# A change to a kernel

A Trainium2 kernel in raw Bass. Each change is traced through the code before it is run; then its result is given, and at the end why.

## The inputs

The reference program's inputs, by name, type and shape:

~~~text
x: float32 [3125, 128]
src: int32 [53125]
dst: int32 [53125]
edge_attr_128: float32 [53125, 128]
edge_attr_64: float32 [53125, 64]
L0_gnn_w1: float32 [320, 128]
L0_gnn_b1: float32 [128]
L0_gnn_w2: float32 [128, 128]
L0_gnn_b2: float32 [128]
L0_gnn_wg: float32 [320, 128]
L0_gnn_bg: float32 [128]
L0_gnn_wu: float32 [256, 128]
L0_gnn_bu: float32 [128]
L1_gnn_W_neigh: float32 [128, 128]
L1_gnn_W_self: float32 [128, 128]
L1_gnn_b_self: float32 [128]
L2_gnn_W1: float32 [128, 128]
L2_gnn_a1s: float32 [128]
L2_gnn_a1d: float32 [128]
L2_gnn_We1: float32 [128, 128]
L2_gnn_ae1: float32 [128]
L2_gnn_b1: float32 [128]
L2_gnn_W2: float32 [128, 128]
L2_gnn_a2s: float32 [128]
L2_gnn_a2d: float32 [128]
L2_gnn_We2: float32 [128, 128]
L2_gnn_ae2: float32 [128]
L2_gnn_b2: float32 [128]
L3_gnn_W_l0: float32 [128, 128]
L3_gnn_b_l0: float32 [128]
L3_gnn_W_r0: float32 [128, 128]
L3_gnn_gamma0: float32 [128]
L3_gnn_beta0: float32 [128]
L3_gnn_W_l1: float32 [128, 128]
L3_gnn_b_l1: float32 [128]
L3_gnn_W_r1: float32 [128, 128]
L3_gnn_gamma1: float32 [128]
L3_gnn_beta1: float32 [128]
~~~

## The kernel

This version passes the check below. Parts that the changes do not touch are left out, as marked.

~~~python
from contextlib import ExitStack, contextmanager, nullcontext
import concourse.bass as bass
from concourse import mybir
ALU = mybir.AluOpType
ACT = mybir.ActivationFunctionType
AX = mybir.AxisListType.X
F32 = mybir.dt.float32
BF16 = mybir.dt.bfloat16
F8 = mybir.dt.float8e4
F16 = mybir.dt.float16
I32 = mybir.dt.int32
P = 128
# ... lines 13 to 18 left out
WP, WA, WB, OFF = 20, 12, 16, 4
# ... lines 20 to 26 left out
def build_program(nc, a, out):
# ... lines 28 to 106 left out
    def cut_blocks(sizes, widths, places):
        return [(sum(sizes[:k]), size, widths[k], places[k]) for k, size in enumerate(sizes)]
# ... lines 109 to 111 left out
    LAST = len(M_BLOCKS)
# ... lines 113 to 132 left out
    DONE = [3 * k + 2 for k in range(LEAP)] + [NT - 2, NT]
    CHUNK = [slice(t0, t1) for t0, t1 in zip([0] + DONE, DONE)]
    assert len(DONE) == LAST
    FAR = [NB * PAIRS, NSB * ATP, NB * J - 1, NB * PAIRS - 1, 2 * LAST, 2 * LAST, LAST - 1]
    too_far = flat_of(cur)[0:1, 1024:1024 + sum(FAR)]
# ... lines 138 to 170 left out
    def prologue():
        with phase("pro") as (tmp, sem):
# ... lines 173 to 181 left out
            origin_f, place_f = tmp("origin_f", [1, 2, LAST]), tmp("place_f", [1, sum(FAR[0:2])])
# ... lines 183 to 198 left out
            with nc.Block() as block:
                @block.vector
                def _(dve):
# ... lines 202 to 294 left out
                    counted("most", dve.tensor_reduce(mrel1[:, :], T_B[0:1, 0:NB], AX, ALU.max))
                    after_("same0")
                    counted("pen_f", dve.tensor_scalar(pen_f[:, :], same_f[:, :], -1.0, BIG, ALU.add, ALU.mult))
                    after_("most")
# ... lines 299 to 313 left out
                def _(pool):
# ... lines 315 to 332 left out
                    for kind, (blocks, used, origins, places) in enumerate(((M_BLOCKS, SBP, origin_m, place_m), (A_BLOCKS, ATP, origin_a, place_a))):
                        here = slice(sum(FAR[0:kind]), sum(FAR[0:kind + 1]))
                        at_f, far = [held[:, here].rearrange("a (s c) -> a s c", c=used) for held in (place_f, too_far)]
                        ends = too_far[:, sum(FAR[0:4 + kind]):sum(FAR[0:5 + kind])].rearrange("a (e k) -> a e k", e=2)
                        for rows, k0, c0 in ((slice(0, LEAP), 0, 0), (slice(LEAP, NSB), LEAP, 0), (slice(LEAP, NSB), LEAP + 1, blocks[LEAP][1])):
                            _, size, width, put = blocks[k0]
                            n, most = rows.stop - rows.start, float(put + width - WP)
# ... lines 340 to 345 left out
                            link(pool.tensor_scalar(far[:, rows, c0:c0 + size], to, put - most, None, ALU.add))
                            link(pool.tensor_scalar(to, to, float(put), most, ALU.add, ALU.min))
                        link(pool.tensor_copy(origins[:, :], origin_f[:, kind, :]))
                        link(pool.tensor_copy(places[:, :], place_f[:, here]))
                    again = too_far[:, sum(FAR[0:2]):sum(FAR[0:3])]
                    link(pool.tensor_tensor(again, first_row[:, 0:NB * J - 1], first_row[:, 1:NB * J], ALU.subtract))
                    link(pool.tensor_scalar(again, again, 1.0, None, ALU.add))
                    gaps = too_far[:, sum(FAR[0:3]):sum(FAR[0:4])]
                    link(pool.tensor_tensor(gaps, pairs[:, 1:NB * PAIRS], pairs[:, 0:NB * PAIRS - 1], ALU.subtract))
                    link(pool.tensor_scalar(gaps, gaps, float(-WP), None, ALU.add))
                    early = too_far[:, sum(FAR[0:6]):sum(FAR)]
# ... lines 357 to 362 left out
                def _(sp):
# ... lines 364 to 382 left out
                    for g in range(NG):
                        rows = slice(cut(g).start * P, cut(g).stop * P)
                        sp.wait_ge(p_ready, -(-tiles_to(g) // 2))
                        sp.dma_start(by_tile(p_tab[rows, :]), both[:, cut(g), 0:2 * P]).then_inc(stored, 16)
                        sp.wait_ge(q_ready, -(-tiles_to(g) // 2))
# ... lines 388 to 492 left out
    def tiles_to(g):
        return GROUPS[g][-1] + 1
# ... lines 495 to 499 left out
        def link(ins):
            ins.then_inc(s, 1)
            count[0] += 1
            engine.wait_ge(s, count[0])
# ... lines 504 to 545 left out
    def update(name, gate=False):
        with phase(name) as (sb, sem):
# ... lines 548 to 560 left out
            with nc.Block() as block:
# ... lines 562 to 578 left out
                def _(pe):
                    if gate:
                        turn_aux(pe, 1, turned)
                    for g in range(NG):
                        reach(pe, summed, tiles_to(g - ZB) if g >= ZB else 0)
# ... lines 584 to 598 left out
                def _(act):
# ... lines 600 to 610 left out
                    for g in range(NG):
# ... lines 612 to 618 left out
                        if gate:
                            act.wait_ge(summed, tiles_to(g))
# ... lines 621 to 628 left out
                def _(dve):
# ... lines 630 to 636 left out
                    def measure(g):
                        if gate:
                            dve.wait_ge(gated, 2 * g + 2)
                        else:
                            dve.wait_ge(summed, tiles_to(g))
# ... lines 642 to 680 left out
    def loaded_starts(engine, frm, most=N):
        _, values = nc.values_load_multi_w_load_instructions(
            frm, engines=[engine], min_val=0, max_val=most,
# ... lines 684 to 1165 left out
    def attention_pass(l, table, rows, rows_in):
        with phase(f"attention{l}") as (sb, sem):
# ... lines 1168 to 1196 left out
            def joined_by(n):
                return n + 1 - sum(block[0] <= n for block in A_BLOCKS)
# ... lines 1199 to 1449 left out
    def mean_build(name, table, x_from, w_self, w_neigh, b):
        with phase(name) as (sb, sem):
# ... lines 1452 to 1457 left out
            most, flag = sb("most", [1, 1]), sb("flag", [1, 1], I32)
# ... lines 1459 to 1486 left out
            def pe_before(b):
                return b // SB_BATCHES * len(BY_PE) + sum(i < b % SB_BATCHES for i in BY_PE)
            def own_before(b):
                return b // SB_BATCHES * len(OWN) + sum(i < b % SB_BATCHES for i in OWN)
# ... lines 1491 to 1503 left out
            with nc.Block() as block:
# ... lines 1505 to 1548 left out
                def _(act):
# ... lines 1550 to 1558 left out
                    def copy_counts(n, values):
                        act.wait_ge(counted, n + 1)
                        if opens(M_BLOCKS, n):
                            act.wait_ge(cleared, sum(block[0] <= n for block in M_BLOCKS))
# ... lines 1563 to 1620 left out
                                if k == 0:
                                    pe.wait_ge(cast0, NG)
                                    pe.wait_ge(cast1, NG)
                                    pe.wait_ge(rest1, NG)
                                if k == 1:
                                    pe.wait_ge(self_taken, NG)
                            mm = pe.matmul(BANKS_D[k % 2][:, 0:width], xs[:, m // 3, m % 3, :], counts[:, home(first) % TABS, m // 3, at:at + width],
                                           start=(m == 0), stop=(m == 3 * NT - 1), skip_group_check=True)
                            if m == 3 * NT - 1:
                                mm.then_inc(applied, 1)
                    def turn_ea(n):
                        b = pe_batch(n)
                        pe.wait_ge(ea_in[b // LB % (ER // LB)], 16 * (b // ER + 1 + (2 if b // LB * LB + LB == NB else 0)))
                        reach(pe, eaT_ready, n)
                        for j in range(J):
                            mm = pe.transpose(EAT[:, j * P:(j + 1) * P], ea128[:, b % ER, j, :], ident[:, :])
                        mm.then_inc(ea_turned, 1)
                    def make_ae(n):
                        pe.wait_ge(eaT_ready, n + 1)
                        if n == AE_COUNT:
                            pe.wait_ge(ae_taken, 1)
                        b = pe_batch(n) % HALF
                        for j in range(J):
                            at = b * J + j
                            mm = pe.matmul(AE[:, at:at + HALF * J + 1:HALF * J], eaT[:, n % 2, j * P:(j + 1) * P], ae_v[:, :], start=True, stop=True)
                        mm.then_inc(ae_made, 1)
                    for k, w, size, n in block_steps(M_BLOCKS):
                        if n in SELF:
                            turn_self(pe, SELF[n])
                        if n is not None and n - 2 in SELF:
                            multiply_self(pe, SELF[n - 2])
                        if n is not None:
                            for at in pe_due(n):
                                turn_ea(at)
                                if at > 0:
                                    make_ae(at - 1)
                            count(n)
                        if k >= 1:
                            apply(k - 1, share(3 * NT, w, size))
                        if n == NDD - 1:
                            make_ae(NSB * len(BY_PE) - 1)
                    pe.wait_ge(flagged, 1)
                    with only_when(pe) as R:
                        fall_pe(pe, R)
                @block.vector
                def _(dve):
                    link = chain(dve, v)
                    def make_lo(n):
                        b, k = n // PAIRS, n % PAIRS
                        reach(dve, counted, n - LR + 2)
                        dve.tensor_tensor(lo[:, n % LR, :, :], lo_iota[:, :].rearrange("p (a n) -> p a n", a=1).broadcast_to([P, 2, P]),
                                          src_lo[:, b, 2 * k:2 * k + 2].rearrange("p (j n) -> p j n", n=1).broadcast_to([P, 2, P]),
                                          ALU.is_equal).then_inc(lo_ready, 1)
                    def make_wide(n):
                        b, k = n // PAIRS, n % PAIRS
                        reach(dve, counted, n - WR + 1)
                        dve.tensor_scalar(wide_a[:, n % WR, :], code_iota[:, 0:NT * WA], code[:, b, 2 * k:2 * k + 1], None, ALU.is_equal)
                        dve.tensor_scalar(wide_b[:, n % WR, :], code_iota[:, :], code[:, b, 2 * k + 1:2 * k + 2], None, ALU.is_equal).then_inc(wide_ready, 1)
                    def make_onto(b):
                        reach(dve, counted, PAIRS * (b - XR) + PAIRS + 1)
                        dve.tensor_tensor(onto[:, b % XR, :, :], lo_iota[:, 1:NT + 1].rearrange("p (a n) -> p a n", a=1).broadcast_to([P, PAIRS, NT]),
                                          next_code[:, b, :].rearrange("p (j n) -> p j n", n=1).broadcast_to([P, PAIRS, NT]),
                                          ALU.is_equal).then_inc(onto_ready, 1)
                    def sum_own(n):
                        b = own_batch(n)
                        dve.wait_ge(ea_in[b // LB % (ER // LB)], 16 * (b // ER + 1 + (2 if b // LB * LB + LB == NB else 0)))
                        reach(dve, own_ready, n - 1)
                        for l in range(2):
                            for j in range(J):
                                ins = dve.scalar_tensor_tensor(out=prod[:, n % 2, l, j, :], in0=ea128[:, b % ER, j, :], scalar=1.0, in1=ae_w[:, l, :],
                                                               op0=ALU.mult, op1=ALU.mult, accum_out=ae[:, l, b, j:j + 1])
                        ins.then_inc(own_ready, 1)
                    def add_dense(k):
                        width = M_BLOCKS[k][2]
                        start = dve.value_load(origin_m[0:1, k:k + 1], min_val=0, max_val=NODES - width)
                        to = acc[:, bass.ds(start, width)]
                        dve.wait_ge(applied, k + 1)
                        if k == 0:
                            dve.wait_ge(acc_clear, 1)
                        reach(dve, added, k)
# ... lines 1701 to 1707 stand in the diff
                    dve.memset(zero[:, :], 0.0).then_inc(nothing, 1)
                    AHEAD = 3
                    for n in range(AHEAD):
                        make_lo(n)
                        make_wide(n)
                    make_onto(0)
                    make_onto(1)
                    for k, w, size, n in block_steps(M_BLOCKS):
                        if n is not None and n + AHEAD < NDD:
                            make_lo(n + AHEAD)
                            make_wide(n + AHEAD)
                            if (n + AHEAD) % PAIRS == 0 and (n + AHEAD) // PAIRS > 1:
                                make_onto((n + AHEAD) // PAIRS)
                        if n is not None:
                            for at in own_due(n):
                                sum_own(at)
                        if n is not None and n - 1 in SPLIT_AT:
                            rest(dve, *SPLIT_AT[n - 1])
                        if n is not None and n - 3 in SELF:
                            dve.wait_ge(rest1, SELF[n - 3] + 1)
                            take_self(dve, SELF[n - 3])
                        if n == FLAG_AT:
                            look_for_general()
                        if k >= 2 and w == 3:
                            add_dense(k - 2)
                    add_dense(LAST - 1)
                    dve.wait_ge(own_ready, NOWN)
                    dve.wait_ge(added, LAST)
                    dve.wait_ge(flagged, 1)
                    with only_when(dve) as R:
                        fall_dve(dve, R)
    def norm_chunks(name, sb, sem, x):
        stats, mean, dif = sb(f"{name}_stats", [P, NT, 6]), sb(f"{name}_mean", [P, NT]), sb(f"{name}_dif", [P, NT])
        var, rstd, shift = sb(f"{name}_var", [P, NT]), sb(f"{name}_rstd", [P, NT]), sb(f"{name}_shift", [P, NT])
        counted, var_ready = sem(f"{name}_counted"), sem(f"{name}_var_ready")
        root_ready, rstd_ready, done_ = sem(f"{name}_root_ready"), sem(f"{name}_rstd_ready"), sem(f"{name}_normed")
        def measure(dve, link, n, c):
            k = CHUNK[c]
            for t in range(k.start, k.stop):
                dve.bn_stats(stats[:, t, :], x[:, t, :]).then_inc(counted, 1)
            dve.wait_ge(counted, n * NT + k.stop)
            link(dve.tensor_tensor(mean[:, k], stats[:, k, 1], stats[:, k, 4], ALU.add))
            link(dve.tensor_tensor(dif[:, k], stats[:, k, 1], stats[:, k, 4], ALU.subtract))
            link(dve.tensor_tensor(var[:, k], stats[:, k, 2], stats[:, k, 5], ALU.add))
            link(dve.tensor_scalar(mean[:, k], mean[:, k], 0.5, None, ALU.mult))
            link(dve.tensor_tensor(dif[:, k], dif[:, k], dif[:, k], ALU.mult))
            link(dve.tensor_scalar(dif[:, k], dif[:, k], 0.25, EPS, ALU.mult, ALU.add))
            dve.scalar_tensor_tensor(out=var[:, k], in0=var[:, k], scalar=1.0 / P, in1=dif[:, k],
                                     op0=ALU.mult, op1=ALU.add).then_inc(var_ready, 1)
        def root(act, n, c):
            act.wait_ge(var_ready, n * LAST + c + 1)
            act.activation(dif[:, CHUNK[c]], var[:, CHUNK[c]], ACT.Sqrt).then_inc(root_ready, 1)
        def deviation(dve, link, n, c):
            k = CHUNK[c]
            dve.wait_ge(root_ready, n * LAST + c + 1)
            link(dve.reciprocal(rstd[:, k], dif[:, k]))
            link(dve.tensor_tensor(dif[:, k], rstd[:, k], rstd[:, k], ALU.mult))
            link(dve.tensor_tensor(dif[:, k], dif[:, k], var[:, k], ALU.mult))
            link(dve.tensor_scalar(dif[:, k], dif[:, k], -0.5, 1.5, ALU.mult, ALU.add))
            link(dve.tensor_tensor(rstd[:, k], rstd[:, k], dif[:, k], ALU.mult))
            dve.scalar_tensor_tensor(out=shift[:, k], in0=mean[:, k], scalar=-1.0, in1=rstd[:, k],
                                     op0=ALU.mult, op1=ALU.mult).then_inc(rstd_ready, 1)
        def normalise(act, n, c):
            act.wait_ge(rstd_ready, n * LAST + c + 1)
            for t in range(CHUNK[c].start, CHUNK[c].stop):
                act.activation(x[:, t, :], x[:, t, :], ACT.Identity, bias=shift[:, t:t + 1], scale=rstd[:, t:t + 1]).then_inc(done_, 1)
        return measure, root, deviation, normalise, done_
    def mean_passes():
        with phase("mean3") as (sb, sem):
            xs = [sb(f"xs{l}", [P, NT, 3, P], BF16) for l in range(2)]
            w, gb = [sb(f"w{l}", [P, 3 * P]) for l in range(2)], sb("gb", [P, 2, 2, P])
            z = h_sb
            BANKS_D, BANKS_U, SPARE = bank[0:4], bank[4:7], bank[7]
            ND, NU = len(BANKS_D), len(BANKS_U)
            xT = scratch[:, 0:GROUP * P]
            acc_clear, affine_in, v = sem("acc_clear"), sem("affine_in"), sem("v")
            cast0, cast1, rest0, rest1 = sem("cast0"), sem("cast1"), sem("rest0"), sem("rest1")
            next_cast0, next_cast1, next_rest0, next_rest1 = sem("next_cast0"), sem("next_cast1"), sem("next_rest0"), sem("next_rest1")
            added, applied, a_made, summed = sem("added"), sem("applied"), sem("a_made"), sem("summed")
            scaled, shifted, relued, joined = sem("scaled"), sem("shifted"), sem("relued"), sem("joined")
            out_stored, tabled, refilled = sem("out_stored"), [sem(f"tabled{l}") for l in range(2)], sem("refilled")
            from_of = [x_sb, cur]
            selves = [self_parts(lambda n, l=l: sem(f"{n}{l}"), from_of[l], a[f"L3_gnn_W_r{l}"], a[f"L3_gnn_W_l{l}"], a[f"L3_gnn_b_l{l}"],
                                 SPARE, xT, flip=True, w=w[l]) for l in range(2)]
            load_self, flip_self, place_self, turn_self, copy_self, multiply_self, take_self, self_sems = zip(*selves)
            self_taken = [s[3] for s in self_sems]
            measure, root, deviation, normalise, normed = norm_chunks("n", sb, sem, z)
            measure2, root2, deviation2, normalise2, normed2 = norm_chunks("m", sb, sem, z)
            cast, rest = thirds(x_sb, xs[0], y_sb, (cast0, cast1, rest0, rest1))
            PARTS = 15
            SELF = {12 + 11 * g: g for g in range(NG)}
            FLIP, PRODUCTS, UPDATE = 8, 3, 4
            assert max(SELF) + 4 < PARTS * LAST
            OUTS = LAST + 1
            def finished(engine):
                engine.wait_ge(out_stored, 16 * OUTS)
            def edges_of(l):
                return edge_pass(f"mean3{l}", lambda n, *shape: sb(f"{n}{l}", *shape), lambda n: sem(f"{n}{l}"), tables[3 + l],
                                 flat(h_sb[:, :, :])[:, 0:2 * UN * PAIRS * P], scratch[:, GROUP * P:GROUP * P + 4 * J * W], finished)
            (only_when, fall_sp, fall_pool, fall_pe, fall_dve) = zip(*[edges_of(l) for l in range(2)])
            with nc.Block() as block:
                @block.sync
                def _(sp):
                    def store_out(n, c):
                        sp.wait_ge(normed2, n * NT + DONE[c])
                        t0, t1 = CHUNK[c].start, CHUNK[c].stop
                        sp.dma_start(by_tile(out[t0 * P:min(t1, FT) * P, :]), z[:, t0:min(t1, FT), :]).then_inc(out_stored, 16)
                        if t1 > FT:
                            sp.dma_start(out[FT * P:N, :], z[0:FR, FT, :]).then_inc(out_stored, 16)
                    load_self[0](sp)
                    clear_spent(sp)
                    load_self[1](sp)
                    for l in range(2):
                        for k, name in enumerate(("gamma", "beta")):
                            sp.dma_start(gb[:, l, k, :], spread(a[f"L3_gnn_{name}{l}"])).then_inc(affine_in, 16)
                    for t in range(2, 2 * NSB):
                        l, s = divmod(t - 2, NSB)
                        sp.wait_ge(applied, (l + 1) * LAST if s == NSB - 1 else l * LAST + s + 1)
                        load_table(sp, t)
                    for c in range(LAST):
                        store_out(0, c)
                    sp.wait_ge(out_stored, 16 * OUTS)
# ... lines 1830 to 1836 stand in the diff
                            store_out(1, c)
                        sp.wait_ge(out_stored, 2 * 16 * OUTS)
                @block.gpsimd
                def _(pool):
                    pool.memset(acc[:, :], 0.0).then_inc(acc_clear, 1)
                    pool.wait_ge(a_made, LAST)
                    pool.memset(acc[:, :], 0.0).then_inc(acc_clear, 1)
                    with only_when[0](pool) as R:
                        for l in range(2):
                            pool.wait_ge(tabled[l], 16 * NG)
                            fall_pool[l](pool, R)
                @block.scalar
                def _(act):
                    def finish(p, c):
                        l, r = p % 2, p // 2
                        root(act, p, c)
                        normalise(act, p, c)
                        if l == 1:
                            root2(act, r, c)
                            normalise2(act, r, c)
                        elif r == 0:
                            act.wait_ge(relued, c + 1)
                            act.copy(xs[1][:, CHUNK[c], 0, :], cur[:, CHUNK[c], :]).then_inc(next_cast0, 1)
                            act.wait_ge(next_rest0, c + 1)
                            act.copy(xs[1][:, CHUNK[c], 1, :], z[:, CHUNK[c], :]).then_inc(next_cast1, 1)
                    for g, k in PARTS_ORDER:
                        cast(act, g, k)
                    for l in range(2):
                        for n in range(PARTS * LAST + UPDATE + 1):
                            if n - 1 in SELF:
                                copy_self[l](act, SELF[n - 1])
                            if n >= PARTS and n % PARTS == UPDATE:
                                finish(l, n // PARTS - 1)
                    with only_when[0](act):
                        for l in range(2):
                            for g in range(NG):
                                copy_self[l](act, g, 1)
                            for c in range(LAST):
                                finish(2 + l, c)
                @block.tensor
                def _(pe):
                    def apply(l, k, parts):
                        _, _, width, at = M_BLOCKS[k]
                        s, q = min(k, NSB - 1), l * LAST + k
                        for m in parts:
                            if m == 0:
                                pe.wait_ge(table_in[s % 2], 16 * ((l * NSB + s) // 2 + 1))
                                reach(pe, added, q - ND + 1)
                            if l == 0 and k == 0 and m % (3 * GROUP) == 0:
                                for s_ in (cast0, cast1, rest1):
                                    pe.wait_ge(s_, m // (3 * GROUP) + 1)
                            if l == 1 and k == 0 and m % 3 == 0:
                                for c in range(LAST):
                                    if m == 3 * CHUNK[c].start:
                                        for s_ in (next_cast0, next_cast1, next_rest1):
                                            pe.wait_ge(s_, c + 1)
                            mm = pe.matmul(BANKS_D[q % ND][:, 0:width], xs[l][:, m // 3, m % 3, :], counts[:, s % 2, m // 3, at:at + width],
                                           start=(m == 0), stop=(m == 3 * NT - 1), skip_group_check=True)
                            if m == 3 * NT - 1:
                                mm.then_inc(applied, 1)
                    def products(p, c):
                        u = p * LAST + c
                        if p < 2:
                            pe.wait_ge(added, u + 1)
                        else:
                            pe.wait_ge(refilled, p - 1)
                        if u >= NU:
                            pe.wait_ge(summed, (u - NU) // LAST * NT + DONE[(u - NU) % LAST])
                        for i, t in enumerate(range(CHUNK[c].start, CHUNK[c].stop)):
                            mm = pe.matmul(BANKS_U[u % NU][:, i * P:(i + 1) * P], acc[:, t * P:(t + 1) * P], w[p % 2][:, P:2 * P], start=True, stop=True)
# ... lines 1907 to 1913 stand in the diff
                        turn_self[l](pe, g, r)
                    for l in range(2):
                        for n in range(PARTS * LAST + UPDATE + 1):
                            if n == FLIP:
                                flip_self[l](pe)
                            if n in SELF:
                                turn(l, SELF[n])
                            if n - 3 in SELF:
                                multiply_self[l](pe, SELF[n - 3])
                            if n >= PARTS and n % PARTS == PRODUCTS:
                                products(l, n // PARTS - 1)
                            if n < PARTS * LAST:
                                apply(l, n // PARTS, share(3 * NT, n % PARTS, PARTS))
                    with only_when[0](pe) as R:
                        for l in range(2):
                            for g in range(NG):
                                turn(l, g, 1)
                                multiply_self[l](pe, g, 1)
                            fall_pe[l](pe, R)
                            for c in range(LAST):
                                products(2 + l, c)
                @block.vector
                def _(dve):
                    link = chain(dve, v)
                    def add_dense(l, k):
                        width, q = M_BLOCKS[k][2], l * LAST + k
                        start = dve.value_load(origin_m[0:1, k:k + 1], min_val=0, max_val=NODES - width)
                        to = acc[:, bass.ds(start, width)]
                        dve.wait_ge(applied, q + 1)
                        if k == 0:
                            dve.wait_ge(acc_clear, l + 1)
                        reach(dve, added, q)
                        dve.tensor_tensor(to, to, BANKS_D[q % ND][:, 0:width], ALU.add).then_inc(added, 1)
                    def finish(p, c):
                        l, r, k, u = p % 2, p // 2, CHUNK[c], p * LAST + c
                        n = k.stop - k.start
                        dve.wait_ge(self_taken[l], r * NG + -(-k.stop // GROUP))
                        dve.wait_ge(a_made, u + 1)
                        for i, t in enumerate(range(k.start, k.stop)):
                            dve.scalar_tensor_tensor(out=z[:, t, :], in0=BANKS_U[u % NU][:, i * P:(i + 1) * P], scalar=rdeg[:, t:t + 1],
                                                     in1=y_sb[:, t, :], op0=ALU.mult, op1=ALU.add).then_inc(summed, 1)
                        dve.wait_ge(summed, p * NT + k.stop)
                        measure(dve, link, p, c)
                        deviation(dve, link, p, c)
                        dve.wait_ge(normed, p * NT + k.stop)
                        dve.wait_ge(affine_in, 16 * 4)
                        dve.tensor_tensor(z[:, k, :], z[:, k, :], over(gb[:, l, 0, :], n), ALU.mult).then_inc(scaled, 1)
                        dve.wait_ge(scaled, u + 1)
                        dve.tensor_tensor(z[:, k, :], z[:, k, :], over(gb[:, l, 1, :], n), ALU.add).then_inc(shifted, 1)
                        dve.wait_ge(shifted, u + 1)
                        if l == 1:
                            dve.scalar_tensor_tensor(out=z[:, k, :], in0=z[:, k, :], scalar=0.0, in1=x_sb[:, k, :],
                                                     op0=ALU.max, op1=ALU.add).then_inc(joined, 1)
                            dve.wait_ge(joined, r * LAST + c + 1)
                            measure2(dve, link, r, c)
                            deviation2(dve, link, r, c)
                            return
                        dve.tensor_scalar(cur[:, k, :], z[:, k, :], 0.0, None, ALU.max).then_inc(relued, 1)
                        if r == 0:
                            dve.wait_ge(next_cast0, c + 1)
                            dve.tensor_tensor(z[:, k, :], cur[:, k, :], xs[1][:, k, 0, :], ALU.subtract).then_inc(next_rest0, 1)
                            dve.wait_ge(next_cast1, c + 1)
                            dve.tensor_tensor(xs[1][:, k, 2, :], z[:, k, :], xs[1][:, k, 1, :], ALU.subtract).then_inc(next_rest1, 1)
                    for g, k in PARTS_ORDER:
                        rest(dve, g, k)
                    for l in range(2):
                        for n in range(PARTS * LAST + UPDATE + 1):
                            if n == FLIP + 1:
                                place_self[l](dve)
                            if n - 4 in SELF:
                                if l == 0:
                                    dve.wait_ge(rest1, SELF[n - 4] + 1)
                                take_self[l](dve, SELF[n - 4])
                            if n >= PARTS and n % PARTS == UPDATE:
                                finish(l, n // PARTS - 1)
                            if n < PARTS * LAST and n % PARTS == PARTS - 1:
                                add_dense(l, n // PARTS)
                    with only_when[0](dve) as R:
                        for l in range(2):
                            for g in range(NG):
# ... lines 1994 to 2268 left out
    def settle_attention(l, a_s, a_d):
        with phase(f"gat{l}") as (sb, sem):
# ... lines 2271 to 2276 left out
            relued, xb_ready, normed, normed_d = sem("relued"), sem("xb_ready"), sem("normed"), sem("normed_d")
# ... lines 2278 to 2282 left out
            with nc.Block() as block:
# ... lines 2284 to 2291 left out
                def _(pool):
# ... lines 2293 to 2297 left out
                    for g in range(NG):
                        pool.wait_ge(shared, tiles_to(g))
# ... lines 2300 to 2302 left out
                def _(pe):
                    for g in range(NG):
                        reach(pe, taken, tiles_to(g - TB) if g >= TB else 0)
# ... lines 2306 to 2327 left out
                def _(dve):
# ... lines 2329 to 2347 left out
                    def share(g):
                        dve.wait_ge(taken, tiles_to(g))
# ... lines 2350 to 2352 left out
                    def use(g):
                        dve.wait_ge(biased, g + 1)
                        if l == 1:
                            dve.tensor_scalar(cur[:, cut(g), :], y_sb[:, cut(g), :], 0.0, None, ALU.max).then_inc(relued, 1)
# ... lines 2357 to 2384 left out
    for l in (1, 2):
        with nc.sbuf_tensor(f"ring{l}", [P, RING, J, P], F32) as rows:
# ... lines 2387 to 2414 left out
~~~

## The check

Each version is built for the chip and then run in the instruction-level simulator with its race detector on. The run must end, and the outputs must be finite and agree with the reference within bounds. A version can fail by a data race, a semaphore race, a deadlock, NaN or inf, wrong values, a read of memory that it has not written, or a refusal by the build. The simulator fills memory that was never written with NaN and refuses most reads of bytes that still belong to an earlier tile.

## Change 1, to the kernel above

~~~diff
--- before.py
+++ after.py
@@ -1701,7 +1701,7 @@
                         dve.tensor_tensor(to, to, BANKS_D[k % 2][:, 0:width], ALU.add).then_inc(added, 1)
                     def look_for_general():
                         link(dve.tensor_reduce(most[:, :], too_far, AX, ALU.max))
-                        link(dve.tensor_scalar(most[:, :], most[:, :], 0.0, 1.0, ALU.max, ALU.min))
+                        link(dve.tensor_scalar(most[:, :], most[:, :], 1.0, 1.0, ALU.max, ALU.min))
                         link(dve.tensor_scalar(most[:, :], most[:, :], 1.0, None, ALU.add))
                         link(dve.tensor_copy(flag[:, :], most[:, :]))
                         dve.tensor_tensor(rounds[:, :], rounds[:, :], flag[:, :], ALU.max).then_inc(flagged, 1)
@@ -1830,7 +1830,7 @@
                     with only_when[0](sp) as R:
                         for l in range(2):
                             if l == 1:
-                                sp.wait_ge(relued, 3 * LAST)
+                                sp.wait_ge(relued, 2 * LAST)
                             store_rows(sp, tables[3 + l], from_of[l], tabled[l])
                             fall_sp[l](sp, R)
                         for c in range(LAST):
@@ -1907,7 +1907,7 @@
                         mm.then_inc(a_made, 1)
                     def turn(l, g, r=0):
                         if l == 1:
-                            pe.wait_ge(relued, r * 2 * LAST + sum(k.start < tiles_to(g) for k in CHUNK))
+                            pe.wait_ge(relued, r * LAST + sum(k.start < tiles_to(g) for k in CHUNK))
                             reach(pe, self_taken[0], (r + 1) * NG)
                         else:
                             reach(pe, self_taken[1], r * NG)
~~~

### Trace

1. Hunks.
 - Hunk 1, `look_for_general` in `mean_build`: the floor of the clamp on `most` goes from 0.0 to 1.0. It touches `most`, `flag`, `rounds` and the semaphore `flagged`; shapes stay [1, 1].
 - Hunk 2, `mean_passes`, SP: the wait on `relued` before the second `store_rows` goes from `3 * LAST` to `2 * LAST`.
 - Hunk 3, `turn` on PE: the base for r=1 in the `relued` wait goes from `r * 2 * LAST` to `r * LAST`.

2. Hunk 1, value. `tensor_scalar(most, most, 1.0, 1.0, ALU.max, ALU.min)` gives max(x,1)=1 or more, then min 1, so 1 for every finite x. The next line adds 1.0, so `most`=2 and `flag`=2. Then `rounds` becomes max(rounds, 2). Before, x at or below 0 gave `flag`=1 and x at or above 1 gave 2. Each step goes through `link`, which waits, so the same-engine read-after-write hazard that the Trainium skill's VectorE page warns of is covered. Both operands are fp32 immediates in SBUF, as before. The instruction and increment counts do not move: `flagged` still gets one.

3. Consequence of hunk 1. `only_when(engine)` appears to guard the general edge pass by `rounds`; its body is left out. With `rounds` at least 2, the guarded blocks in `mean_build` and `mean_passes` should run on every input. Is that a wrong result? The guarded block recomputes the aggregate and, in `mean_passes`, stores `out` again, so a correct general path gives the same answer. The bodies `fall_sp`, `fall_pool`, `fall_pe` and `fall_dve` are left out.

4. Who increments `relued` in `mean_passes`? The one printed line is in DVE `finish`: `dve.tensor_scalar(cur..., 0.0, None, ALU.max).then_inc(relued, 1)`, after `if l == 1: ... return`. So only p=0 and p=2 reach it, LAST each. After p=0 it is LAST, after p=1 still LAST, after p=2 2·LAST. The old thresholds 3·LAST (SP) and 2·LAST+count (PE) exceed the printed total and could be met only if the guarded block never ran. That settles the disagreement with the earlier constant.

5. Hunk 2 run by hand. SP, l=0: `store_rows` of `x_sb`, then `fall_sp[0]`. At l=1 it waits for `relued` = 2·LAST, which comes at the end of p=2, c=LAST-1. By then all chunks of `cur` hold the second round's values, so the DMA reads finished bytes. Is `cur` overwritten later? p=3 has l=1 and returns before the write. Closed.

6. Hunk 3 by hand. PE at l=1, r=1, g=0 waits LAST + sum(k.start < tiles_to(0)), which covers the chunks starting within group 0; the last group needs 2·LAST. The p=2 chunks take `relued` to LAST+1, LAST+2 and so on in DVE order, so each value certifies the chunks read. For r=0 nothing changes. With one incrementing queue, no second increment can meet the wait.

7. Cycle check in the guarded block. PE: turns for l=0 reach `self_taken[1]` ≥ NG, met after the ordinary passes; then `fall_pe[0]`, then `products(2, c)` on `refilled` ≥ 1. Its bank wait at u=2·LAST asks `summed` from chunk u-NU, already past or earlier in DVE order. ACT: all `copy_self[0](g, 1)`, then `finish(2, c)`, whose `root` waits `var_ready` 2·LAST+c+1. The printed DVE `finish(2, c)` waits `a_made` 2·LAST+c+1 and `normed` 2·NT+stop, in the same order. PE then takes l=1 turns. No cycle shows. DVE's calls after `for g in range(NG):` are left out.

8. Other counters for r=1. `joined` is waited at r·LAST+c+1 and p=3 raises it from LAST; `measure2` and `deviation2` use n=r; `normed2` is waited by `store_out(1, c)` at NT+DONE[c]. `next_cast0` and `next_rest0` are guarded by r == 0 on both ACT and DVE. All agree.

9. Buffers. Does reusing `h_sb` (which is `z`) race with the first output DMA? SP waits `out_stored` 16·OUTS, OUTS=LAST+1, and `finished` gives the edge pass the same wait; its call sites are unseen. `xT` is `scratch[:, 0:GROUP*P]` and the edge pass starts at GROUP*P, so they are disjoint. `acc` is cleared by Pool after `a_made` ≥ LAST. In p=2, `cur` is rewritten after ACT's copy was awaited through `next_cast0`, and after the first-round PE turns, which precede `products(2, c)` in matmul order.

10. Weighing. The printed counters agree with the new thresholds, and the general path, now forced, should run through. The riskiest access is the second `store_rows` of `cur`, closed by `sp.wait_ge(relued, 2 * LAST)` against exactly 2·LAST increments. The residual risk lies in the left-out fallback bodies; a hang or race there would be the likeliest failure. The forecast is a pass.

Verdict before the run: it passes the check (chance of passing: 69 in 100).

### Result

The version passed the check.

## Why change 1 passed

A near version deadlocked:

~~~text
DeadlockException: Deadlock detected!
simulate(): machine quiescent with 17 timeline(s) still parked — deadlock:
  core 0 I-43106: parked on SemWait { wait: SyncWait { sync_type: semaphore, id: 234, ant_name: Some("mean3_relued"), wait_mode: sem_ge_imm, wait_value: Some(27), wait_reg: None }, receive_overhead_ns: 0 }
  core 0 I-43308: parked on SemWait { wait: SyncWait { sync_type: semaphore, id: 238, ant_name: Some("mean3_tabled1"), wait_mode: sem_ge_imm, wait_value: Some(112), wait_reg: None }, receive_overhead_ns: 8 }
[cut]
~~~

From that version to this one:

~~~diff
--- before.py
+++ after.py
@@ -1831,5 +1831,5 @@
                         for l in range(2):
                             if l == 1:
-                                sp.wait_ge(relued, 3 * LAST)
+                                sp.wait_ge(relued, 2 * LAST)
                             store_rows(sp, tables[3 + l], from_of[l], tabled[l])
                             fall_sp[l](sp, R)
@@ -1908,5 +1908,5 @@
                     def turn(l, g, r=0):
                         if l == 1:
-                            pe.wait_ge(relued, r * 2 * LAST + sum(k.start < tiles_to(g) for k in CHUNK))
+                            pe.wait_ge(relued, r * LAST + sum(k.start < tiles_to(g) for k in CHUNK))
                             reach(pe, self_taken[0], (r + 1) * NG)
                         else:
~~~

The rule comes from the code: a wait for at least n on a semaphore returns only if the increments that can precede it reach n. In `mean_passes` the one printed increment of `relued` follows `if l == 1: ... return` in DVE `finish`, so only p=0 and p=2 raise it, `LAST` times each.

The near version's message shows SP's wait value as 27, which is `3 * LAST`, so `LAST` is 9 and the total is 18. SP was parked there for ever. The wait on `mean3_tabled1` for 112, which is `16 * NG` with `NG` 7, follows: Pool waits for the `store_rows` that SP never issued. PE's old base, 18 plus at least 1, was also out of reach; its entry is not in the printed part of the message.

The new lines ask for 18 on SP, and 9 plus the count of chunks needed on PE, so at most 18. SP therefore stores `cur` only after the whole second-round `relued` pass, and `cur` is not rewritten afterwards because p=3 returns first.

The unreachable thresholds also stand in the passing kernel. What protected them is likely `only_when`: with the old clamp `flag` could be 1 and the guarded block skipped. The floor of 1.0 makes `flag` 2.

On a chip. No chip run of this version is shown, and a pass in the simulator leaves that open.

The trace in hindsight. The forecast was right. Steps 4 to 6 decided it: counting who raises `relued` gives `LAST` per round, 18 in all.

Step 4 is false where it says the old thresholds "could be met only if the guarded block never ran". They could be met never: 27 on SP and at least 19 on PE exceed 18, and with the block skipped the total is only 9. Skipping the block skipped the waits.

Step 2 has two slips that do not bear on the result. The immediates are not in SBUF: the two constants are carried in the instruction. Not each step goes through `link` either: the last one, the `tensor_tensor` on `rounds`, raises `flagged` instead, which DVE awaits before `only_when`.

Steps 3, 7 and 9 rested on left-out lines: `only_when`, the `fall_` bodies, DVE's calls in the guarded block and the places of `finished`. The pass settles these for the simulator and this input.

To carry over. When a change forces a seldom-taken branch to run, recount every semaphore that the branch waits on from the lines that increment it, round by round, since a threshold inside a skipped block may never have been tested.
